# A change to a kernel

A Trainium2 kernel in Tile for eight cores. Each change is traced through the code before it is run; then its result is given, and at the end why.

## The inputs

From the reference program:

~~~python
kernel_name = 'mk_seq_postln_d1_jaxref_r4_67778f'
~~~

The reference program's inputs, by name, type and shape, before any split over the cores:

~~~text
L0_attn_x: bfloat16 [8, 512, 256]
L0_attn_Wqkv: bfloat16 [256, 768]
L0_attn_Wo: bfloat16 [256, 256]
L0_attn_bo: bfloat16 [256]
L0_ffn_ln1_w: bfloat16 [256]
L0_ffn_ln1_b: bfloat16 [256]
L0_ffn_w_qkv: bfloat16 [256, 768]
L0_ffn_w_proj: bfloat16 [256, 256]
L0_ffn_ln2_w: bfloat16 [256]
L0_ffn_ln2_b: bfloat16 [256]
L0_ffn_gate_w: bfloat16 [256, 8]
L0_ffn_gate_b: bfloat16 [8]
L0_ffn_w1: bfloat16 [8, 256, 1024]
L0_ffn_w2: bfloat16 [8, 1024, 256]
~~~

## The kernel

This version passes the check below. Parts that the changes do not touch are left out, as marked.

~~~python
import math
import numpy as np
import concourse.bass as bass
from concourse import mybir
A = mybir.ActivationFunctionType
ALU = mybir.AluOpType
AX = mybir.AxisListType
BF = mybir.dt.bfloat16
FP = mybir.dt.float16
F32 = mybir.dt.float32
I32 = mybir.dt.int32
T, D, H, HD, E, HID = 512, 256, 16, 16, 8, 1024
NT = T // 128
CORES = ("core_a", "core_b", "hbm")
def input_shard_spec():
    return {"L0_attn_x": (CORES, None, None)}
def _tables():
    half = HD // 2
    inv = 1.0 / 10000.0 ** (np.arange(half, dtype=np.float32) / np.float32(half))
    tok = np.arange(T, dtype=np.float32).reshape(128, NT).T.reshape(-1)
    ang = tok[None, :] * inv[:, None]
    c, s = np.cos(ang), np.sin(ang)
    ct = np.concatenate([c, c], 0)
    st = np.concatenate([-s, s], 0)
    return np.concatenate([np.tile(ct, (8, 1)), np.tile(st, (8, 1))], 1).astype(np.float32)
def kernel(tc, ins, outs):
    nc = tc.nc
    p = np.arange(128)
    blk = (p[:, None] // 16 == p[None, :] // 16).astype(np.float32)
    tri = (p[:, None] < p[None, :]).astype(np.float32)
    eye = np.eye(128, dtype=np.float32)
    mask = np.stack([(p // 16) % 2 == 0, (p // 16) % 2 == 1], 1).astype(np.float32)
    rev = np.tile(E - np.arange(E, dtype=np.float32), (128, 1))
    pj = p[:, None] + 128.0 * np.arange(4)[None, :]
    rope_d = nc.inline_tensor(_tables().astype(mybir.dt.np(BF)), name="rope_d")
    mats_d = nc.inline_tensor(np.concatenate([eye, blk, tri], 1).astype(mybir.dt.np(BF)), name="mats_d")
    eyef_d = nc.inline_tensor(np.concatenate([eye, mask, rev, pj], 1).astype(np.float32), name="eyef_d")
    iota_d = nc.inline_tensor(np.concatenate([np.tile(1.0 + np.arange(T), (128, 1)), eye], 1).astype(np.float16), name="iota_d")
    EPS = 1e-5
    with tc.sbuf_pool(name="w", bufs=1) as wp:
        mats = wp.tile([128, 3, 128], BF, name="mats")
        nc.sync.dma_start(out=mats[:, 0:2], in_=mats_d[:, 0:256].rearrange("p (a b) -> p a b", a=2))
        x = wp.tile([128, NT, D], BF, name="x")
        xv = ins["L0_attn_x"][0].rearrange("(p t) d -> p t d", t=NT)
        nc.scalar.dma_start(out=x[:, 0:2], in_=xv[:, 0:2])
        wqkv = wp.tile([128, 2, 3 * D], BF, name="wqkv")
        wv = ins["L0_attn_Wqkv"][:, :].rearrange("(k p) n -> p k n", p=128)
        nc.sync.dma_start(out=wqkv[:, :, 0:512], in_=wv[:, :, 0:512])
        identb, blkones, trib = mats[:, 0, :], mats[:, 1, :], mats[:, 2, :]
        rope = wp.tile([128, 2, T], BF, name="rope")
        nc.scalar.dma_start(out=x[:, 2:4], in_=xv[:, 2:4])
        nc.sync.dma_start(out=rope[:], in_=rope_d[:].rearrange("p (a b) -> p a b", a=2))
        eyef = wp.tile([128, 142], F32, name="eyef")
        nc.scalar.dma_start(out=eyef[:], in_=eyef_d[:])
        identf, revc, pjc = eyef[:, 0:128], eyef[:, 130:138], eyef[:, 138:142]
        nc.sync.dma_start(out=wqkv[:, :, 512:768], in_=wv[:, :, 512:768])
        nc.sync.dma_start(out=mats[:, 2], in_=mats_d[:, 256:384])
        iotah = wp.tile([128, T + 128], FP, name="iotah")
        nc.sync.dma_start(out=iotah[:], in_=iota_d[:])
        iota, eyeh = iotah[:, 0:T], iotah[:, T:T + 128]
        wo = wp.tile([128, 2, D], BF, name="wo")
        nc.sync.dma_start(out=wo[:], in_=ins["L0_attn_Wo"][:, :].rearrange("(k p) n -> p k n", p=128))
        bo = wp.tile([128, D], BF, name="bo")
        nc.sync.dma_start(out=bo[:], in_=ins["L0_attn_bo"][:].rearrange("(o n) -> o n", o=1).to_broadcast([128, D]))
        lnrow = wp.tile([8, 128], BF, name="lnrow")
        for i, n in enumerate(("ln1_w", "ln1_b", "ln2_w", "ln2_b")):
            nc.sync.dma_start(out=lnrow[2 * i:2 * i + 2, :], in_=ins["L0_ffn_" + n][:].rearrange("(k p) -> k p", p=128))
        wqkv2 = wp.tile([128, 2, 3 * D], BF, name="wqkv2")
        nc.sync.dma_start(out=wqkv2[:], in_=ins["L0_ffn_w_qkv"][:, :].rearrange("(k p) n -> p k n", p=128))
        wpj = wp.tile([128, 2, D], BF, name="wpj")
        nc.sync.dma_start(out=wpj[:], in_=ins["L0_ffn_w_proj"][:, :].rearrange("(k p) n -> p k n", p=128))
        gw = wp.tile([128, 2, E], BF, name="gw")
        nc.sync.dma_start(out=gw[:], in_=ins["L0_ffn_gate_w"][:, :].rearrange("(k p) n -> p k n", p=128))
        gb = wp.tile([1, E], BF, name="gb")
        nc.sync.dma_start(out=gb[:], in_=ins["L0_ffn_gate_b"][:].rearrange("(o n) -> o n", o=1))
        w1 = wp.tile([128, E, 2, HID], BF, name="w1")
        w2 = wp.tile([128, E, 8, D], BF, name="w2")
# ... lines 78 to 81 left out
        eps = wp.tile([128, 2], F32, name="eps")
        nc.vector.memset(eps[:, 0:1], 1e-6)
        nc.vector.memset(eps[:, 1:2], EPS)
        mhalf = wp.tile([128, 4], F32, name="mhalf")
        nc.gpsimd.memset(mhalf[:], -0.5)
        onesr = wp.tile([1, 128], BF, name="onesr")
        nc.vector.memset(onesr[:], 1.0)
        onesb = wp.tile([128, 128], BF, name="onesb")
        nc.gpsimd.memset(onesb[:], 1.0)
        onesh = wp.tile([128, 128], FP, name="onesh")
        nc.gpsimd.memset(onesh[:], 1.0)
        onesm = wp.tile([128, 128], FP, name="onesm")
        nc.gpsimd.memset(onesm[:], 1.0 / D)
        one8 = wp.tile([128, E], F32, name="one8")
        nc.gpsimd.memset(one8[:], 1.0)
        cz = wp.tile([128, E + 1], F32, name="cz")
        nc.gpsimd.memset(cz[:], 0.0)
        vaug1, vaug2 = [], []
        for h in range(2):
            v_ = wp.tile([128, 2, H, 17], BF, name=f"vaug1_{h}")
            nc.gpsimd.memset(v_[:, :, :, 16:17], 1.0)
            vaug1.append(v_)
        for h in range(2):
            v_ = wp.tile([128, 2, H, 17], FP, name=f"vaug2_{h}")
            nc.gpsimd.memset(v_[:, :, :, 16:17], 1.0)
            vaug2.append(v_)
        wsw = wp.tile([128, 2, 2, 16, 2, 8], BF, name="wsw")
        wv4 = wqkv[:, :, 0:512].rearrange("p k (s h c i) -> p k s h c i", s=2, c=2, i=8)
        def swap(m, eng):
            hs = slice(8 * m, 8 * m + 8)
            for k in range(2):
                for c in range(2):
                    eng.tensor_copy(wsw[:, k, :, hs, c, :], wv4[:, k, :, hs, 1 - c, :])
        xb = wp.tile([128, NT, D], FP, name="xb")
# ... lines 116 to 119 left out
        def forward(safe):
            a_cm, r_cm = tc.sbuf_pool(name="a", bufs=1), tc.sbuf_pool(name="r", bufs=3)
            ap = a_cm.__enter__()
            rp = r_cm.__enter__()
            rsum = ap.tile([128, 2, NT, H], F32, name="rsum")
            QUADS = [(m, par) for m in range(2) for par in range(2)]
            at_cm = tc.sbuf_pool(name="at", bufs=1)
            atp = at_cm.__enter__()
            x1 = atp.tile([128, NT, D], F32, name="x1")
            x2 = ap.tile([128, NT, D], F32, name="x2")
            x3 = ap.tile([128, NT, D], F32, name="x3")
            z2h = [ap.tile([128, 2, D], FP, name=f"z2h{h}") for h in range(2)]
            lnc = ap.tile([128, 8], F32, name="lnc")
            hT = [atp.tile([128, 2, 256], FP, name=f"hT{h}") for h in range(2)]
            xT = [atp.tile([128, 2, 256], BF, name=f"xT{h}") for h in range(2)]
            O1 = [atp.tile([128, 2, D], BF, name=f"O1_{h}") for h in range(2)]
            O2 = [atp.tile([128, 2, D], FP, name=f"O2_{h}") for h in range(2)]
            KQ = [[atp.tile([128, 2, 256], BF, name=f"k1_{m}{h}") for h in range(2)] for m in range(2)]
            KT = [[KQ[m][h][:, 0] for h in range(2)] for m in range(2)]
            QT = [[[atp.tile([128, 256], BF, name=f"q1_{m}{c}{h}") for h in range(2)] for c in range(2)] for m in range(2)]
            KT2 = [[atp.tile([128, 256], FP, name=f"k2_{m}{h}") for h in range(2)] for m in range(2)]
            QT2 = [[[atp.tile([128, 256], FP, name=f"q2_{m}{c}{h}") for h in range(2)] for c in range(2)] for m in range(2)]
            x1g = ap.tile([128, NT, E], F32, name="x1g")
            good = ap.tile([128, 5], F32, name="good")
            ghl = ap.tile([128, 2, 2, E], FP, name="ghl")
            cbt = ap.tile([128, E], F32, name="cbt")
            wg = ap.tile([128, 2, 2, E], FP, name="wg")
            ohb = ap.tile([128, NT, E], BF, name="ohb")
            yts = [ap.tile([128, 2, T], BF, name=f"yt{i}") for i in range(3)]
            for i in range(3):
                nc.gpsimd.memset(yts[i][:], 0.0)
            ps_cm = tc.psum_pool(name="ps", bufs=3)
            psp = ps_cm.__enter__()
            pm_cm = tc.psum_pool(name="pm", bufs=1)
            pmp = pm_cm.__enter__()
            def misc(shape, dt=F32):
                return pmp.tile(shape, dt, tag="m", name="m", bufs=1)
            def one(tag, shape, dt=F32):
                return (psp if tag == "s" else pmp).tile(shape, dt, tag=tag, name=tag, **({} if tag == "s" else {"bufs": 1}))
            def scores(KT, QT, ai, m, par, qh, kp):
                ss = [psp.tile([128, 2, 2, 256], F32, tag="s", name="s") for _ in range(2)]
                for kk in range(2):
                    for g in range(4):
                        r = slice(32 * g, 32 * g + 32)
                        nc.tensor.matmul(ss[g // 2][:, g % 2, kk, :], KT[m][kp][r, kk * 128:(kk + 1) * 128], QT[m][par][qh][r, :], start=True, stop=True)
                out = []
                for u in range(2):
                    P = atp.tile([128, 2, 2, 256], BF, tag="P", name="P", bufs=18)
                    nc.scalar.activation(P[:], ss[u][:], A.Exp, scale=0.25)
                    out.append(P)
                return out
            def values(Ps, V, O, ai, m, par, qh):
                last = ai == 1 and qh == 1 and m == 1 and par == 1
                av = one("av", [128, 2, 4, 17])
                rec = rp.tile([128, 2, 4], F32, tag="rec", name="rec")
                Ov = O[qh][:].rearrange("p t (m g c i) -> p t m g c i", m=2, c=2, i=16)
# ... lines 176 to 192 left out
            def rsqrt(outp, inp):
                nc.gpsimd.tensor_tensor(outp, inp, mhalf[:, 0:inp.shape[1]], ALU.pow)
            def stats(mv, src):
                st = rp.tile([128, 6], F32, tag="st", name="st")
                nc.vector.bn_stats(st[:], src)
                nc.vector.bn_aggr(mv, st[:])
            def norm(out, src, mv, r):
                nc.vector.tensor_scalar(out, src, mv, r, ALU.subtract, ALU.mult)
            def xtr(h, tag):
                m_ = one(tag, [128, 2, 2, 128], BF)
                for k in range(2):
                    for t in range(2):
                        nc.tensor.transpose(m_[:, k, t, :], x[:, 2 * h + t, k * 128:(k + 1) * 128], identb)
                nc.vector.tensor_copy(xT[h][:].rearrange("p a b -> p (a b)"), m_[:].rearrange("p k a b -> p (k a b)"))
            def prep(m, h, ta, tb):
# ... lines 208 to 215 left out
                sq = rp.tile([128, 2, 256], BF, tag="sq", name="sq")
                if m == 0:
                    nc.scalar.activation(sq[:], pA[:], A.Square)
                tt = rp.tile([128, 2, 2, 256], BF, tag="tt", name="tt")
                nc.vector.tensor_tensor(tt[:, 1], pB[:], rc[1], ALU.mult)
                nc.vector.tensor_tensor(tt[:, 0], pA[:], rc[0], ALU.mult)
                q = rp.tile([128, 2, 256], BF, tag="q", name="q")
# ... lines 223 to 227 left out
                l = rp.tile([128, 2, 256], F32, tag="l", name="l")
                nc.scalar.activation(l[:], ms[:], A.Ln, bias=eps[:, 0:1])
                rr = rp.tile([128, 2, 256], BF, tag="rr", name="rr")
# ... lines 231 to 236 left out
            def vproj(h):
                mv_ = one(("m", "av")[h], [128, 2, D])
                for t in range(2):
                    for k in range(2):
                        nc.tensor.matmul(mv_[:, t, :], xT[h][:, k, t * 128:(t + 1) * 128], wqkv[:, k, 512:768], start=(k == 0), stop=(k == 1))
                nc.vector.tensor_copy(vaug1[h][:, :, :, 0:16], mv_[:].rearrange("p t (h i) -> p t h i", h=H))
            def gate_prep():
# ... lines 244 to 250 left out
                wt = rp.tile([128, 2, 2, 128], BF, tag="wt", name="wt", bufs=1)
                nc.vector.tensor_copy(wt[:], mt[:])
                gp = rp.tile([128, 2, 2, E], F32, tag="gp", name="gp", bufs=1)
# ... lines 254 to 256 left out
                gh = rp.tile([128, 2, 2, 2, E], FP, tag="gh", name="gh", bufs=1)
# ... lines 258 to 266 left out
                gpp = rp.tile([128, 2, E], F32, tag="gpp", name="gpp", bufs=1)
# ... lines 268 to 279 left out
            def vproj2(qh, tag):
                mv_ = one(tag, [128, 2, D])
                for tt in range(2):
                    for k in range(2):
                        nc.tensor.matmul(mv_[:, tt, :], hT[qh][:, k, tt * 128:(tt + 1) * 128], wqkv2[:, k, 512:768], start=(k == 0), stop=(k == 1))
                nc.vector.tensor_copy(vaug2[qh][:, :, :, 0:16], mv_[:].rearrange("p t (h i) -> p t h i", h=H))
            def post1(qh):
# ... lines 287 to 295 left out
                oT = rp.tile([128, 2, 2, 128], BF, tag="oT", name="oT")
# ... lines 297 to 301 left out
                mv = rp.tile([128, 2, 2], F32, tag="mv", name="mv")
                for tt in range(2):
                    stats(mv[:, tt, :], u[:, tt, :])
                vv = rp.tile([128, 4], F32, tag="vv", name="vv")
                rs = rp.tile([128, 4], F32, tag="rs", name="rs")
# ... lines 307 to 310 left out
                z = rp.tile([128, 2, D], FP, tag="z", name="z")
# ... lines 312 to 336 left out
            def x1gate(qh):
# ... lines 338 to 344 left out
                xf = rp.tile([128, 2, 2, 2, 128], FP, tag="xf", name="xf", bufs=1)
# ... lines 346 to 354 left out
            def post2(qh):
                t0 = 2 * qh
                mv = rp.tile([128, 2, 2], F32, tag="mv", name="mv")
                rs = rp.tile([128, 4], F32, tag="rs", name="rs")
                def project(oT, u, lp, tt):
                    for k in range(2):
                        nc.tensor.matmul(u, oT(k), wpj[:, k, :], start=(k == 0), stop=(k == 1))
                    for i, (k, c) in enumerate(((0, 0), (1, 0), (0, 1), (1, 1))):
                        nc.tensor.matmul(lp[:, tt, :], oT(k), wg[:, c, k, :], start=(i == 0), stop=(i == 3))
                def resid(u, tt):
                    nc.vector.tensor_tensor(x2[:, t0 + tt, :], u, x1[:, t0 + tt, :], ALU.add)
                    stats(mv[:, tt, :], x2[:, t0 + tt, :])
                def finite():
                    if not safe:
                        nc.vector.tensor_scalar(good[:, 3 + qh:4 + qh], mv[:, 0, 1:2], mv[:, 1, 1:2], 1e30, ALU.add, ALU.is_lt)
                if qh == 0:
# ... lines 371 to 374 left out
                    oT = rp.tile([128, 2, 2, 128], FP, tag="oT2", name="oT2")
# ... lines 376 to 384 left out
                    vv = rp.tile([128, 4], F32, tag="vv", name="vv")
                    nc.gpsimd.tensor_scalar(vv[:, 0:2], mv[:, :, 1], EPS, None, ALU.add)
                    rsqrt(rs[:, 0:2], vv[:, 0:2])
                else:
                    oTs = []
                    for tt in range(2):
                        mo = psp.tile([128, 2, 128], FP, tag="s", name="s")
                        for k in range(2):
                            nc.tensor.transpose(mo[:, k, :], O2[qh][:, tt, k * 128:(k + 1) * 128], eyeh)
                        oTt = rp.tile([128, 2, 128], FP, tag=f"oT2{tt}", name=f"oT2{tt}", bufs=1)
# ... lines 395 to 401 left out
                    for tt in range(2):
                        u = psp.tile([128, D], F32, tag="s", name="s")
                        project(lambda k: oTs[tt][:, k, :], u[:], lp, tt)
                        us.append(u)
                    for tt in range(2):
                        resid(us[tt][:], tt)
                    finite()
                    yield
                    lv = rp.tile([128, 2], F32, tag="lv", name="lv", bufs=1)
                    nc.scalar.activation(lv[:], mv[:, :, 1], A.Ln, bias=eps[:, 1:2])
                    nc.scalar.activation(rs[:, 0:2], lv[:], A.Exp, scale=-0.5)
                l1 = rp.tile([128, 2, E], F32, tag="l1", name="l1")
                nc.vector.tensor_tensor(l1[:], lp[:], x1g[:, t0:t0 + 2, :], ALU.add)
                lg = rp.tile([128, 2, E], F32, tag="lg", name="lg")
                for tt in range(2):
                    nc.vector.scalar_tensor_tensor(lg[:, tt, :], l1[:, tt, :], rs[:, tt:tt + 1], cbt[:], ALU.mult, ALU.add)
                mx = rp.tile([128, 2], F32, tag="mx", name="mx")
                nc.vector.tensor_reduce(mx[:], lg[:], AX.X, ALU.max)
                oh = rp.tile([128, 2, E], F32, tag="oh", name="oh")
                for tt in range(2):
                    nc.vector.scalar_tensor_tensor(oh[:, tt, :], lg[:, tt, :], mx[:, tt:tt + 1], revc, ALU.is_ge, ALU.mult)
                mi = rp.tile([128, 2], F32, tag="mi", name="mi")
                nc.vector.tensor_reduce(mi[:], oh[:], AX.X, ALU.max)
                nc.vector.tensor_tensor(ohb[:, t0:t0 + 2, :], revc.unsqueeze(1).to_broadcast([128, 2, E]), mi[:].unsqueeze(2).to_broadcast([128, 2, E]), ALU.is_equal)
                if qh == 0:
                    for tt in range(2):
                        norm(z2h[qh][:, tt, :], x2[:, t0 + tt, :], mv[:, tt, 0:1], rs[:, tt:tt + 1])
                else:
                    nmr = rp.tile([128, 2], F32, tag="nmr", name="nmr", bufs=1)
                    nc.vector.scalar_tensor_tensor(nmr[:], mv[:, :, 0], -1.0, rs[:, 0:2], ALU.mult, ALU.mult)
                    for tt in range(2):
                        nc.scalar.activation(z2h[qh][:, tt, :], x2[:, t0 + tt, :], A.Identity, bias=nmr[:, tt:tt + 1], scale=rs[:, tt:tt + 1])
                nc.gpsimd.tensor_tensor(x3[:, t0:t0 + 2, :], x2[:, t0:t0 + 2, :], x1[:, t0:t0 + 2, :], ALU.add)
                yield
            def sane(i, part):
                n = part.shape[1]
                ge = rp.tile([128, 4 * H], F32, tag="ge", name="ge", bufs=2)
                nc.vector.tensor_scalar(ge[:, 0:n], part, 1e-30, None, ALU.is_ge)
                nc.vector.scalar_tensor_tensor(ge[:, 0:n], part, 1e34, ge[:, 0:n], ALU.is_le, ALU.mult)
                nc.vector.tensor_reduce(good[:, i:i + 1], ge[:, 0:n], AX.X, ALU.min)
            def attend_max(ai):
                K_, Q_, V_, O_ = (KT, KT2)[ai], (QT, QT2)[ai], (vaug1, vaug2)[ai], (O1, O2)[ai]
                for h in range(H):
                    m, g, par = h // 8, (h % 8) // 2, h % 2
                    r = slice(32 * g, 32 * g + 32)
                    for half in range(2):
                        S = psp.tile([128, 2, 2, 256], F32, tag="s", name="s")
                        for tt in range(2):
                            for kp in range(2):
                                nc.tensor.matmul(S[:, tt, kp, :], Q_[m][par][half][r, tt * 128:(tt + 1) * 128], K_[m][kp][r, :], start=True, stop=True)
                        mx = rp.tile([128, 2, 2], F32, tag="smx", name="smx", bufs=2)
                        nc.vector.tensor_reduce(mx[:, 0, :], S[:].rearrange("p t a b -> p t (a b)"), AX.X, ALU.max)
                        nc.vector.tensor_scalar(mx[:, 1, :], mx[:, 0, :], -0.25, None, ALU.mult)
                        P = atp.tile([128, 2, 2, 256], BF, tag="P", name="P", bufs=18)
# ... lines 456 to 462 left out
                        PTs = atp.tile([128, 2, 2, 256], BF, tag="P", name="P", bufs=18)
# ... lines 464 to 469 left out
                        rec = rp.tile([128, 2], F32, tag="srec", name="srec", bufs=2)
                        nc.vector.reciprocal(rec[:], av[:, :, 16])
                        nc.vector.tensor_tensor(O_[half][:, :, h * 16:(h + 1) * 16], av[:, :, 0:16], rec[:].unsqueeze(2).to_broadcast([128, 2, 16]), ALU.mult)
            def drain(*gens):
                for g in gens:
                    for _ in g:
                        pass
            ET = mybir.EngineType
# ... lines 478 to 483 left out
            U = [(0, m, par, qh) for qh in range(2) for m, par in QUADS] + [(1, m, par, qh) for qh in range(2) for m, par in QUADS]
# ... lines 485 to 488 left out
            def pair(n):
                u, kp = order[n]
                ai, m, par, qh = U[u]
                Ps.setdefault(u, []).append(scores((KT, KT2)[ai], (QT, QT2)[ai], ai, m, par, qh, kp))
            AVG = {}
            def av(u):
                if u not in AVG:
                    ai, m, par, qh = U[u]
                    AVG[u] = values(Ps[u], (vaug1, vaug2)[ai], (O1, O2)[ai], ai, m, par, qh)
                return AVG[u]
            def step(g, n=1):
                for _ in range(n):
                    next(g, None)
# ... lines 502 to 513 left out
            else:
# ... lines 515 to 535 left out
                for n in range(32):
                    pair(n)
                    for f in fill[n]:
# ... lines 539 to 542 left out
                        elif isinstance(f, int):
                            step(av(f))
                        else:
                            step(*f)
                    if n == 28:
# ... lines 548 to 550 left out
            if not safe:
                ms_cm.__exit__(None, None, None)
                bk_cm.__exit__(None, None, None)
            mm_cm = tc.manual_schedule(engines={ET.PE, ET.DVE, ET.Activation, ET.Pool})
            mm_cm.__enter__()
            mc = misc([128, NT + 1, E])
            nc.tensor.matmul(mc[:, 0, :], trib, ohb[:, 0, :], start=True, stop=True)
            nc.tensor.matmul(mc[:, 1:5, :], onesb[:], ohb[:, 0:1, :].to_broadcast([128, 4, E]), start=True, stop=False)
            nc.tensor.matmul(mc[:, 2:5, :], onesb[:], ohb[:, 1:2, :].to_broadcast([128, 3, E]), start=False, stop=False)
            nc.tensor.matmul(mc[:, 1, :], trib, ohb[:, 1, :], start=False, stop=False)
            nc.tensor.matmul(mc[:, 3:5, :], onesb[:], ohb[:, 2:3, :].to_broadcast([128, 2, E]), start=False, stop=False)
            nc.tensor.matmul(mc[:, 4, :], onesb[:], ohb[:, 3, :], start=False, stop=False)
            nc.tensor.matmul(mc[:, 2, :], trib, ohb[:, 2, :], start=False, stop=False)
            nc.tensor.matmul(mc[:, 3, :], trib, ohb[:, 3, :], start=False, stop=True)
            nc.scalar.preload_act_table_set("gelu_apprx_tanh_and_others")
            cnt = ap.tile([1, E], I32, name="cnt")
            nc.vector.tensor_scalar(cnt[:], mc[0:1, NT, :], 1.0, None, ALU.max)
            posE = ap.tile([128, NT, E], F32, name="posE")
            nc.vector.scalar_tensor_tensor(posE[:], mc[:, 0:NT, :], 1.0, ohb[:], ALU.add, ALU.mult)
            nc.vector.tensor_copy(cz[:, 1:E + 1], mc[:, NT, :])
            pm_cm.__exit__(None, None, None)
            ps_cm.__exit__(None, None, None)
            at_cm.__exit__(None, None, None)
            mo_cm = tc.sbuf_pool(name="mo", bufs=1)
            mop = mo_cm.__enter__()
            def counts(eng, et):
                return nc.values_load_multi_w_load_instructions(cnt[0:1, :], engines=[et], min_val=1, max_val=T, skip_runtime_bounds_check_because="a count of one-hot rows clamped to 1..T")[1]
            def shapes(eng, vals, dims, o=0):
                rs_ = [eng.shape_register(o + i) for i in range(E)]
                for i in range(0, E, 4):
                    eng.move_shape(rs_[i:i + 4], [dims(v) for v in vals[i:i + 4]])
                return rs_
            srP = shapes(nc.tensor, counts(nc.tensor, ET.PE), lambda v: [(1, v)])
            ca = counts(nc.scalar, ET.Activation)
            srB = shapes(nc.scalar, ca, lambda v: [(1, v)])
            srA = shapes(nc.scalar, ca, lambda v: [(1, v), (T, 2)], E)
            cv = counts(nc.vector, ET.DVE)
            srV = shapes(nc.vector, cv, lambda v: [(1, v)])
            ys = mop.tile([128, 2, 2 * T], BF, name="ys")
            W = 2 * D
            obs = [mop.tile([128, W + 2 * h], BF, name=f"ob{h}") for h in range(2)]
            if safe:
                nc.vector.memset(obs[1][:, W:W + 2], 0.0)
            PT = mop.tile([128, NT, T], BF, name="PT")
            p2_cm = tc.psum_pool(name="p2", bufs=1)
            pp = p2_cm.__enter__()
            er_cm = tc.sbuf_pool(name="er", bufs=2)
            er = er_cm.__enter__()
            hbs, xss, Pes = {}, {}, {}
            def onehot(e, ts=range(NT)):
                if e not in Pes:
                    Pes[e] = er.tile([128, NT, T], BF, tag="Pe", name="Pe", bufs=3)
                for t in ts:
                    nc.vector.tensor_scalar(Pes[e][:, t, :].shape_from_register(srV[e]), iota.shape_from_register(srV[e]), posE[:, t, e:e + 1], None, ALU.is_equal)
            def dispatch(e):
                xs = er.tile([128, 2, T], BF, tag="xs", name="xs")
                for k in range(2):
                    xp = pp.tile([128, T], F32, tag="xp", name="xp", bufs=2)
                    for t in range(NT):
                        nc.tensor.matmul(xp[:].shape_from_register(srP[e]), z2h[t // 2][:, t % 2, k * 128:(k + 1) * 128], Pes[e][:, t, :].shape_from_register(srP[e]), start=(t == 0), stop=(t == NT - 1))
                    if k == 0:
                        nc.vector.tensor_scalar(xs[:, k, :].shape_from_register(srV[e]), xp[:].shape_from_register(srV[e]), lnc[:, 4 + k:5 + k], lnc[:, 6 + k:7 + k], ALU.mult, ALU.add)
                    else:
                        nc.scalar.activation(xs[:, k, :].shape_from_register(srB[e]), xp[:].shape_from_register(srB[e]), A.Identity, bias=lnc[:, 6 + k:7 + k], scale=lnc[:, 4 + k:5 + k])
                xss[e] = xs
            def up(e, mps):
                if e not in hbs:
                    hbs[e] = er.tile([128, 8, T], BF, tag="hb", name="hb")
                for mp in mps:
                    hp = pp.tile([128, 2, T], F32, tag="hp", name="hp", bufs=2)
                    for mi_ in range(2):
                        mt = 2 * mp + mi_
                        for k in range(2):
                            nc.tensor.matmul(hp[:, mi_, :].shape_from_register(srP[e]), w1[:, e, k, mt * 128:(mt + 1) * 128], xss[e][:, k, :].shape_from_register(srP[e]), start=(k == 0), stop=(k == 1))
                    nc.scalar.activation(hbs[e][:, 2 * mp:2 * mp + 2, :].shape_from_register(srA[e]), hp[:].shape_from_register(srA[e]), A.Gelu_apprx_tanh)
            def down(e):
                for d in range(2):
                    yp = pp.tile([128, T], F32, tag="yp", name="yp", bufs=2)
                    for kh in range(8):
                        nc.tensor.matmul(yp[:].shape_from_register(srP[e]), w2[:, e, kh, d * 128:(d + 1) * 128], hbs[e][:, kh, :].shape_from_register(srP[e]), start=(kh == 0), stop=(kh == 7))
                    if d == 0:
                        nc.vector.tensor_copy(yts[e % 3][:, d, :].shape_from_register(srV[e]), yp[:].shape_from_register(srV[e]))
                    else:
                        nc.scalar.activation(yts[e % 3][:, d, :].shape_from_register(srB[e]), yp[:].shape_from_register(srB[e]), A.Identity)
                if e < E - 2:
                    nc.gpsimd.tensor_copy(ys[:, :, bass.ds(bases[e], T)], yts[e % 3][:])
                else:
                    nc.vector.tensor_copy(ys[:, :, bass.ds(basesV[e], T)], yts[e % 3][:])
            def load_bases(et):
                return nc.values_load_multi_w_load_instructions(basei[0:1, :], engines=[et], min_val=0, max_val=T, skip_runtime_bounds_check_because="a partial sum of the counts of T rows")[1]
            onehot(0)
            onehot(1, (0, 1))
            dispatch(0)
            onehot(1, (2, 3))
            base = ap.tile([128, E], F32, name="base")
            nc.vector.tensor_tensor_scan(base[:], one8[:], cz[:, 0:E], 0.0, ALU.mult, ALU.add)
            basei = ap.tile([1, E], I32, name="basei")
            nc.vector.tensor_copy(basei[:], base[0:1, :])
            x3h = mop.tile([128, NT, D], FP, name="x3h")
            nc.gpsimd.tensor_copy(x3h[:], x3[:])
            bm1 = ap.tile([128, E], F32, name="bm1")
            nc.gpsimd.tensor_scalar(bm1[:], base[:], -1.0, None, ALU.add)
            sl8 = mop.tile([128, NT, E], F32, name="sl8")
            nc.gpsimd.tensor_tensor(sl8[:], posE[:], bm1[:].unsqueeze(1).to_broadcast([128, NT, E]), ALU.add)
            nc.gpsimd.tensor_tensor(sl8[:], sl8[:], ohb[:], ALU.mult)
            slot = mop.tile([128, NT], F32, name="slot")
            dg = mop.tile([128, NT, 128], FP, name="dg")
            slb = mop.tile([128, T], FP, name="slb")
            gm = mop.tile([128, 1], BF, name="gm")
            for e in range(E):
                up(e, (0, 1))
                if e + 2 < E:
                    onehot(e + 2)
                if e + 1 < E:
                    dispatch(e + 1)
                up(e, (2, 3))
                if e == 0:
                    bases = load_bases(ET.Pool)
                if e == 5:
                    basesV = load_bases(ET.DVE)
                if e > 0:
                    down(e - 1)
                if e == 1:
                    nc.vector.tensor_reduce(slot[:], sl8[:], AX.X, ALU.add)
                    for t in range(NT):
                        nc.gpsimd.tensor_scalar(dg[:, t, :], eyeh, slot[:, t:t + 1], None, ALU.mult)
                    if not safe:
                        nc.vector.tensor_reduce(gm[:], good[:], AX.X, ALU.min)
                if e == 2:
                    mb = pp.tile([128, T], F32, tag="xp", name="xp", bufs=2)
                    nc.tensor.matmul(mb[:], onesh[:], dg[:].rearrange("p a b -> p (a b)"), start=True, stop=True)
                    nc.scalar.copy(slb[:], mb[:])
                if e in (3, 4, 5, 6):
                    j = e - 3
                    nc.vector.tensor_scalar(PT[:, j, :], slb[:], pjc[:, j:j + 1], None, ALU.is_equal)
                if e == 3 and not safe:
                    gs = pp.tile([128, T], F32, tag="xp", name="xp", bufs=2)
                    nc.tensor.matmul(gs[:, 0:2], onesb[:], gm[:].to_broadcast([128, 2]), start=True, stop=True)
                    nc.vector.tensor_scalar(obs[1][:, W:W + 2], gs[:, 0:2], 127.5, None, ALU.is_lt)
            down(E - 1)
            er_cm.__exit__(None, None, None)
            p2_cm.__exit__(None, None, None)
            nc.scalar.preload_act_table_set("natural_log_exp_and_others")
            p3_cm = tc.psum_pool(name="p3", bufs=4)
            pp = p3_cm.__enter__()
            ev = [mop.tile([128, 8, W + 2 * h], BF, name=f"ev{h}") for h in range(2)]
            yy = [mop.tile([128, D], BF, name=f"yy{j}") for j in range(NT)]
            ytr = []
            for j in range(NT):
                y = pp.tile([128, 2, 128], BF, tag="c", name="c")
                for d in range(2):
                    nc.tensor.transpose(y[:, d, :], ys[:, d, j * 128:(j + 1) * 128], identb)
                ytr.append(y)
                (nc.vector.tensor_copy if j % 2 == 0 else nc.scalar.copy)(yy[j][:], y[:].rearrange("p a b -> p (a b)"))
            us = [pp.tile([128, D], F32, tag="cc", name="cc") for t in range(NT)]
            for t in range(NT):
                nc.tensor.matmul(us[t][:], eyeh, x3h[:, t, :], start=True, stop=False)
            mv = mop.tile([128, NT, 2], F32, name="mvf")
            rs = mop.tile([128, NT], F32, name="rsf")
            lv = mop.tile([128, NT], F32, name="lvf")
            nmr = mop.tile([128, NT], F32, name="nmrf")
            def combine(t):
                for j in range(NT):
                    nc.tensor.matmul(us[t][:], PT[:, j, t * 128:(t + 1) * 128], yy[j][:], start=False, stop=(j == NT - 1))
                stats(mv[:, t, :], us[t][:])
            def finish(hf):
                a, b = 2 * hf, 2 * hf + 1
                nc.scalar.activation(lv[:, a:a + 2], mv[:, a:a + 2, 1], A.Ln, bias=eps[:, 1:2])
                nc.scalar.activation(rs[:, a:a + 2], lv[:, a:a + 2], A.Exp, scale=-0.5)
                nc.vector.scalar_tensor_tensor(nmr[:, b:b + 1], mv[:, b, 0:1], -1.0, rs[:, b:b + 1], ALU.mult, ALU.mult)
                norm(obs[hf][:, 0:D], us[a][:], mv[:, a, 0:1], rs[:, a:a + 1])
                nc.scalar.activation(obs[hf][:, D:W], us[b][:], A.Identity, bias=nmr[:, b:b + 1], scale=rs[:, b:b + 1])
# ... lines 723 to 745 left out
        bad = wp.tile([1, 1], I32, name="bad")
# ... lines 747 to 751 left out
~~~

## The check

Each version is built for the chip and then run in the instruction-level simulator with its race detector on. The run must end, and the outputs must be finite and agree with the reference within bounds. A version can fail by a data race, a semaphore race, a deadlock, NaN or inf, wrong values, a read of memory that it has not written, or a refusal by the build. The simulator fills memory that was never written with NaN and refuses most reads of bytes that still belong to an earlier tile. Tile gives a tile its slot at its first write; tiles of one tag take their slots in the order in which the code first writes them, while other ready work may be reordered; a deadlock over slots is found when the kernel is built.

## Change 1, to the kernel above

~~~diff
--- before.py
+++ after.py
@@ -35,7 +35,7 @@
     rope_d = nc.inline_tensor(_tables().astype(mybir.dt.np(BF)), name="rope_d")
     mats_d = nc.inline_tensor(np.concatenate([eye, blk, tri], 1).astype(mybir.dt.np(BF)), name="mats_d")
     eyef_d = nc.inline_tensor(np.concatenate([eye, mask, rev, pj], 1).astype(np.float32), name="eyef_d")
-    iota_d = nc.inline_tensor(np.concatenate([np.tile(1.0 + np.arange(T), (128, 1)), eye], 1).astype(np.float16), name="iota_d")
+    iota_d = nc.inline_tensor(np.concatenate([np.tile(0.0 + np.arange(T), (128, 1)), eye], 1).astype(np.float16), name="iota_d")
     EPS = 1e-5
     with tc.sbuf_pool(name="w", bufs=1) as wp:
         mats = wp.tile([128, 3, 128], BF, name="mats")
@@ -145,9 +145,7 @@
             cbt = ap.tile([128, E], F32, name="cbt")
             wg = ap.tile([128, 2, 2, E], FP, name="wg")
             ohb = ap.tile([128, NT, E], BF, name="ohb")
-            yts = [ap.tile([128, 2, T], BF, name=f"yt{i}") for i in range(3)]
-            for i in range(3):
-                nc.gpsimd.memset(yts[i][:], 0.0)
+            ohl = ap.tile([128, NT, E], BF, name="ohl")
             ps_cm = tc.psum_pool(name="ps", bufs=3)
             psp = ps_cm.__enter__()
             pm_cm = tc.psum_pool(name="pm", bufs=1)
@@ -423,6 +421,7 @@
                 mi = rp.tile([128, 2], F32, tag="mi", name="mi")
                 nc.vector.tensor_reduce(mi[:], oh[:], AX.X, ALU.max)
                 nc.vector.tensor_tensor(ohb[:, t0:t0 + 2, :], revc.unsqueeze(1).to_broadcast([128, 2, E]), mi[:].unsqueeze(2).to_broadcast([128, 2, E]), ALU.is_equal)
+                nc.vector.tensor_tensor(ohl[:, t0:t0 + 2, :], revc.unsqueeze(1).to_broadcast([128, 2, E]), mi[:].unsqueeze(2).to_broadcast([128, 2, E]), ALU.is_lt)
                 if qh == 0:
                     for tt in range(2):
                         norm(z2h[qh][:, tt, :], x2[:, t0 + tt, :], mv[:, tt, 0:1], rs[:, tt:tt + 1])
@@ -548,147 +547,133 @@
                         sane(0, rsum[:, 0].rearrange("p t h -> p (t h)"))
                         sane(1, rsum[:, 1, 0:2, :].rearrange("p t h -> p (t h)"))
                 sane(2, rsum[:, 1, 2:4, :].rearrange("p t h -> p (t h)"))
+            mc = misc([128, NT + 2, E])
+            def spread(w, oh, t, a, b, **kw):
+                nc.tensor.matmul(mc[:, a:b, :], w, oh[:, t:t + 1, :].to_broadcast([128, b - a, E]), **kw)
+            for t in range(NT):
+                spread(onesb[:], ohl, t, 0, NT + 1, start=(t == 0), stop=False)
+                if t == 0:
+                    spread(onesb[:], ohb, t, NT + 1, NT + 2, start=True, stop=False)
+                spread(onesb[:], ohb, t, t + 2, NT + (1 if t == 0 else 2), start=False, stop=False)
+                spread(trib, ohb, t, t + 1, t + 2, start=False, stop=(t == NT - 1))
             if not safe:
                 ms_cm.__exit__(None, None, None)
                 bk_cm.__exit__(None, None, None)
             mm_cm = tc.manual_schedule(engines={ET.PE, ET.DVE, ET.Activation, ET.Pool})
             mm_cm.__enter__()
-            mc = misc([128, NT + 1, E])
-            nc.tensor.matmul(mc[:, 0, :], trib, ohb[:, 0, :], start=True, stop=True)
-            nc.tensor.matmul(mc[:, 1:5, :], onesb[:], ohb[:, 0:1, :].to_broadcast([128, 4, E]), start=True, stop=False)
-            nc.tensor.matmul(mc[:, 2:5, :], onesb[:], ohb[:, 1:2, :].to_broadcast([128, 3, E]), start=False, stop=False)
-            nc.tensor.matmul(mc[:, 1, :], trib, ohb[:, 1, :], start=False, stop=False)
-            nc.tensor.matmul(mc[:, 3:5, :], onesb[:], ohb[:, 2:3, :].to_broadcast([128, 2, E]), start=False, stop=False)
-            nc.tensor.matmul(mc[:, 4, :], onesb[:], ohb[:, 3, :], start=False, stop=False)
-            nc.tensor.matmul(mc[:, 2, :], trib, ohb[:, 2, :], start=False, stop=False)
-            nc.tensor.matmul(mc[:, 3, :], trib, ohb[:, 3, :], start=False, stop=True)
-            nc.scalar.preload_act_table_set("gelu_apprx_tanh_and_others")
-            cnt = ap.tile([1, E], I32, name="cnt")
-            nc.vector.tensor_scalar(cnt[:], mc[0:1, NT, :], 1.0, None, ALU.max)
-            posE = ap.tile([128, NT, E], F32, name="posE")
-            nc.vector.scalar_tensor_tensor(posE[:], mc[:, 0:NT, :], 1.0, ohb[:], ALU.add, ALU.mult)
-            nc.vector.tensor_copy(cz[:, 1:E + 1], mc[:, NT, :])
+            first = ap.tile([1, 1], FP, name="first")
+            nc.scalar.activation(first[:], z2h[1][0:1, 1, 0:1], A.Gelu_apprx_tanh)
+            sl8 = ap.tile([128, NT, E], F32, name="sl8")
+            nc.vector.tensor_tensor(sl8[:], mc[:, 1:NT + 1, :], ohb[:], ALU.mult)
+            slot = ap.tile([128, NT], F32, name="slot")
+            nc.vector.tensor_reduce(slot[:], sl8[:], AX.X, ALU.add)
+            cnt = ap.tile([1, 2, E], I32, name="cnt")
+            nc.vector.tensor_scalar(cnt[:, 0, :], mc[0:1, NT + 1, :], 1.0, None, ALU.max)
+            nc.vector.tensor_copy(cnt[:, 1, :], mc[0:1, 0, :])
             pm_cm.__exit__(None, None, None)
             ps_cm.__exit__(None, None, None)
             at_cm.__exit__(None, None, None)
             mo_cm = tc.sbuf_pool(name="mo", bufs=1)
             mop = mo_cm.__enter__()
-            def counts(eng, et):
-                return nc.values_load_multi_w_load_instructions(cnt[0:1, :], engines=[et], min_val=1, max_val=T, skip_runtime_bounds_check_because="a count of one-hot rows clamped to 1..T")[1]
-            def shapes(eng, vals, dims, o=0):
-                rs_ = [eng.shape_register(o + i) for i in range(E)]
+            def loads(et, row, lo):
+                return nc.values_load_multi_w_load_instructions(cnt[0:1, row, :], engines=[et], min_val=lo, max_val=T, skip_runtime_bounds_check_because="counts of T rows and their partial sums")[1]
+            def shapes(eng, vals, dims):
+                rs_ = [eng.shape_register(i) for i in range(E)]
                 for i in range(0, E, 4):
                     eng.move_shape(rs_[i:i + 4], [dims(v) for v in vals[i:i + 4]])
                 return rs_
-            srP = shapes(nc.tensor, counts(nc.tensor, ET.PE), lambda v: [(1, v)])
-            ca = counts(nc.scalar, ET.Activation)
-            srB = shapes(nc.scalar, ca, lambda v: [(1, v)])
-            srA = shapes(nc.scalar, ca, lambda v: [(1, v), (T, 2)], E)
-            cv = counts(nc.vector, ET.DVE)
-            srV = shapes(nc.vector, cv, lambda v: [(1, v)])
-            ys = mop.tile([128, 2, 2 * T], BF, name="ys")
             W = 2 * D
             obs = [mop.tile([128, W + 2 * h], BF, name=f"ob{h}") for h in range(2)]
+            ys = mop.tile([128, 2, 2 * T], BF, name="ys")
+            xs = mop.tile([128, 2, 2 * T], BF, name="xs")
+            nc.gpsimd.memset(xs[:, :, T:2 * T], 0.0)
+            yts = [mop.tile([128, 2, T], BF, name=f"yt{i}") for i in range(3)]
+            xe = [mop.tile([128, 2, T], BF, name=f"xe{e}") for e in range(E)]
+            x3h = mop.tile([128, NT, D], FP, name="x3h")
+            nc.gpsimd.tensor_copy(x3h[:], x3[:])
+            gm = mop.tile([128, 1], BF, name="gm")
+            Pf = [mop.tile([128, T], BF, name=f"Pf{t}") for t in range(NT)]
+            dg = [mop.tile([128, 2, 128], FP, name=f"dg{t}") for t in range(2)]
+            slb = mop.tile([128, T], FP, name="slb")
+            PT = mop.tile([128, NT, T], BF, name="PT")
+            px_cm = tc.psum_pool(name="px", bufs=1)
+            px = px_cm.__enter__()
+            xp = [px.tile([128, T], F32, name=f"xp{k}") for k in range(2)]
+            mb = px.tile([128, T], F32, name="mb")
+            gs = px.tile([128, 2], F32, name="gs")
+            for t in range(NT):
+                nc.vector.tensor_scalar(Pf[t][:], iota, slot[:, t:t + 1], None, ALU.is_equal)
+                if t < 2:
+                    nc.scalar.activation(dg[0][:, t, :], eyeh, A.Identity, scale=slot[:, t:t + 1])
+                else:
+                    nc.gpsimd.tensor_scalar(dg[1][:, t - 2, :], eyeh, slot[:, t:t + 1], None, ALU.mult)
+                for k in range(2):
+                    nc.tensor.matmul(xp[k][:], z2h[t // 2][:, t % 2, k * 128:(k + 1) * 128], Pf[t][:], start=(t == 0), stop=(t == NT - 1))
             if safe:
                 nc.vector.memset(obs[1][:, W:W + 2], 0.0)
-            PT = mop.tile([128, NT, T], BF, name="PT")
+            else:
+                nc.vector.tensor_reduce(gm[:], good[:], AX.X, ALU.min)
+            srA = shapes(nc.scalar, loads(ET.Activation, 0, 1), lambda v: [(1, v), (T, 2)])
+            baseV = loads(ET.DVE, 1, 0)
+            nc.vector.tensor_scalar(xs[:, 0, 0:T], xp[0][:], lnc[:, 4:5], lnc[:, 6:7], ALU.mult, ALU.add)
+            nc.scalar.activation(xs[:, 1, 0:T], xp[1][:], A.Identity, bias=lnc[:, 7:8], scale=lnc[:, 5:6])
+            srP = shapes(nc.tensor, loads(ET.PE, 0, 1), lambda v: [(1, v)])
+            for h in range(2):
+                nc.tensor.matmul(mb[:, h * 256:(h + 1) * 256], onesh[:], dg[h][:].rearrange("p a b -> p (a b)"), start=True, stop=True)
+            def slices(*es):
+                for e in es:
+                    nc.vector.tensor_copy(xe[e][:], xs[:, :, bass.ds(baseV[e], T)])
+            slices(0, 1)
+            nc.vector.tensor_copy(slb[:], mb[:])
+            if not safe:
+                nc.tensor.matmul(gs[:], onesb[:], gm[:].to_broadcast([128, 2]), start=True, stop=True)
+                nc.vector.tensor_scalar(obs[1][:, W:W + 2], gs[:], 127.5, None, ALU.is_lt)
+            slices(2)
+            srV = shapes(nc.vector, loads(ET.DVE, 0, 1), lambda v: [(1, v)])
+            px_cm.__exit__(None, None, None)
             p2_cm = tc.psum_pool(name="p2", bufs=1)
             pp = p2_cm.__enter__()
-            er_cm = tc.sbuf_pool(name="er", bufs=2)
-            er = er_cm.__enter__()
-            hbs, xss, Pes = {}, {}, {}
-            def onehot(e, ts=range(NT)):
-                if e not in Pes:
-                    Pes[e] = er.tile([128, NT, T], BF, tag="Pe", name="Pe", bufs=3)
-                for t in ts:
-                    nc.vector.tensor_scalar(Pes[e][:, t, :].shape_from_register(srV[e]), iota.shape_from_register(srV[e]), posE[:, t, e:e + 1], None, ALU.is_equal)
-            def dispatch(e):
-                xs = er.tile([128, 2, T], BF, tag="xs", name="xs")
-                for k in range(2):
-                    xp = pp.tile([128, T], F32, tag="xp", name="xp", bufs=2)
-                    for t in range(NT):
-                        nc.tensor.matmul(xp[:].shape_from_register(srP[e]), z2h[t // 2][:, t % 2, k * 128:(k + 1) * 128], Pes[e][:, t, :].shape_from_register(srP[e]), start=(t == 0), stop=(t == NT - 1))
-                    if k == 0:
-                        nc.vector.tensor_scalar(xs[:, k, :].shape_from_register(srV[e]), xp[:].shape_from_register(srV[e]), lnc[:, 4 + k:5 + k], lnc[:, 6 + k:7 + k], ALU.mult, ALU.add)
-                    else:
-                        nc.scalar.activation(xs[:, k, :].shape_from_register(srB[e]), xp[:].shape_from_register(srB[e]), A.Identity, bias=lnc[:, 6 + k:7 + k], scale=lnc[:, 4 + k:5 + k])
-                xss[e] = xs
+            hp, yp = [], []
+            hp.append(pp.tile([128, 2, T], F32, name="hp0"))
+            for d in range(2):
+                yp.append(pp.tile([128, T], F32, name=f"yp{d}"))
+            for i in range(1, 3):
+                hp.append(pp.tile([128, 2, T], F32, name=f"hp{i}"))
+            hb = [mop.tile([128, 8, T], BF, name=f"hb{i}") for i in range(3)]
+            for y_ in yts:
+                nc.gpsimd.memset(y_[:], 0.0)
+            baseG = loads(ET.Pool, 1, 0)
             def up(e, mps):
-                if e not in hbs:
-                    hbs[e] = er.tile([128, 8, T], BF, tag="hb", name="hb")
                 for mp in mps:
-                    hp = pp.tile([128, 2, T], F32, tag="hp", name="hp", bufs=2)
+                    h = hp[(4 * e + mp) % 3]
                     for mi_ in range(2):
                         mt = 2 * mp + mi_
                         for k in range(2):
-                            nc.tensor.matmul(hp[:, mi_, :].shape_from_register(srP[e]), w1[:, e, k, mt * 128:(mt + 1) * 128], xss[e][:, k, :].shape_from_register(srP[e]), start=(k == 0), stop=(k == 1))
-                    nc.scalar.activation(hbs[e][:, 2 * mp:2 * mp + 2, :].shape_from_register(srA[e]), hp[:].shape_from_register(srA[e]), A.Gelu_apprx_tanh)
-            def down(e):
-                for d in range(2):
-                    yp = pp.tile([128, T], F32, tag="yp", name="yp", bufs=2)
-                    for kh in range(8):
-                        nc.tensor.matmul(yp[:].shape_from_register(srP[e]), w2[:, e, kh, d * 128:(d + 1) * 128], hbs[e][:, kh, :].shape_from_register(srP[e]), start=(kh == 0), stop=(kh == 7))
-                    if d == 0:
-                        nc.vector.tensor_copy(yts[e % 3][:, d, :].shape_from_register(srV[e]), yp[:].shape_from_register(srV[e]))
+                            nc.tensor.matmul(h[:, mi_, :].shape_from_register(srP[e]), w1[:, e, k, mt * 128:(mt + 1) * 128], xe[e][:, k, :].shape_from_register(srP[e]), start=(k == 0), stop=(k == 1))
+                    nc.scalar.activation(hb[e % 3][:, 2 * mp:2 * mp + 2, :].shape_from_register(srA[e]), h[:].shape_from_register(srA[e]), A.Gelu_apprx_tanh)
+            def down(e, d):
+                for kh in range(8):
+                    nc.tensor.matmul(yp[d][:].shape_from_register(srP[e]), w2[:, e, kh, d * 128:(d + 1) * 128], hb[e % 3][:, kh, :].shape_from_register(srP[e]), start=(kh == 0), stop=(kh == 7))
+                nc.vector.tensor_copy(yts[e % 3][:, d, :].shape_from_register(srV[e]), yp[d][:].shape_from_register(srV[e]))
+                if d == 1:
+                    if e < E - 2:
+                        nc.gpsimd.tensor_copy(ys[:, :, bass.ds(baseG[e], T)], yts[e % 3][:])
                     else:
-                        nc.scalar.activation(yts[e % 3][:, d, :].shape_from_register(srB[e]), yp[:].shape_from_register(srB[e]), A.Identity)
-                if e < E - 2:
-                    nc.gpsimd.tensor_copy(ys[:, :, bass.ds(bases[e], T)], yts[e % 3][:])
+                        nc.vector.tensor_copy(ys[:, :, bass.ds(baseV[e], T)], yts[e % 3][:])
+            up(0, range(4))
+            for e in range(E):
+                if e + 1 < E:
+                    up(e + 1, (0, 1))
+                    if e + 3 < E:
+                        slices(e + 3)
+                    down(e, 0)
+                    up(e + 1, (2, 3))
+                    down(e, 1)
+                    if e < NT:
+                        nc.vector.tensor_scalar(PT[:, e, :], slb[:], pjc[:, e:e + 1], None, ALU.is_equal)
                 else:
-                    nc.vector.tensor_copy(ys[:, :, bass.ds(basesV[e], T)], yts[e % 3][:])
-            def load_bases(et):
-                return nc.values_load_multi_w_load_instructions(basei[0:1, :], engines=[et], min_val=0, max_val=T, skip_runtime_bounds_check_because="a partial sum of the counts of T rows")[1]
-            onehot(0)
-            onehot(1, (0, 1))
-            dispatch(0)
-            onehot(1, (2, 3))
-            base = ap.tile([128, E], F32, name="base")
-            nc.vector.tensor_tensor_scan(base[:], one8[:], cz[:, 0:E], 0.0, ALU.mult, ALU.add)
-            basei = ap.tile([1, E], I32, name="basei")
-            nc.vector.tensor_copy(basei[:], base[0:1, :])
-            x3h = mop.tile([128, NT, D], FP, name="x3h")
-            nc.gpsimd.tensor_copy(x3h[:], x3[:])
-            bm1 = ap.tile([128, E], F32, name="bm1")
-            nc.gpsimd.tensor_scalar(bm1[:], base[:], -1.0, None, ALU.add)
-            sl8 = mop.tile([128, NT, E], F32, name="sl8")
-            nc.gpsimd.tensor_tensor(sl8[:], posE[:], bm1[:].unsqueeze(1).to_broadcast([128, NT, E]), ALU.add)
-            nc.gpsimd.tensor_tensor(sl8[:], sl8[:], ohb[:], ALU.mult)
-            slot = mop.tile([128, NT], F32, name="slot")
-            dg = mop.tile([128, NT, 128], FP, name="dg")
-            slb = mop.tile([128, T], FP, name="slb")
-            gm = mop.tile([128, 1], BF, name="gm")
-            for e in range(E):
-                up(e, (0, 1))
-                if e + 2 < E:
-                    onehot(e + 2)
-                if e + 1 < E:
-                    dispatch(e + 1)
-                up(e, (2, 3))
-                if e == 0:
-                    bases = load_bases(ET.Pool)
-                if e == 5:
-                    basesV = load_bases(ET.DVE)
-                if e > 0:
-                    down(e - 1)
-                if e == 1:
-                    nc.vector.tensor_reduce(slot[:], sl8[:], AX.X, ALU.add)
-                    for t in range(NT):
-                        nc.gpsimd.tensor_scalar(dg[:, t, :], eyeh, slot[:, t:t + 1], None, ALU.mult)
-                    if not safe:
-                        nc.vector.tensor_reduce(gm[:], good[:], AX.X, ALU.min)
-                if e == 2:
-                    mb = pp.tile([128, T], F32, tag="xp", name="xp", bufs=2)
-                    nc.tensor.matmul(mb[:], onesh[:], dg[:].rearrange("p a b -> p (a b)"), start=True, stop=True)
-                    nc.scalar.copy(slb[:], mb[:])
-                if e in (3, 4, 5, 6):
-                    j = e - 3
-                    nc.vector.tensor_scalar(PT[:, j, :], slb[:], pjc[:, j:j + 1], None, ALU.is_equal)
-                if e == 3 and not safe:
-                    gs = pp.tile([128, T], F32, tag="xp", name="xp", bufs=2)
-                    nc.tensor.matmul(gs[:, 0:2], onesb[:], gm[:].to_broadcast([128, 2]), start=True, stop=True)
-                    nc.vector.tensor_scalar(obs[1][:, W:W + 2], gs[:, 0:2], 127.5, None, ALU.is_lt)
-            down(E - 1)
-            er_cm.__exit__(None, None, None)
+                    down(e, 0)
+                    down(e, 1)
             p2_cm.__exit__(None, None, None)
             nc.scalar.preload_act_table_set("natural_log_exp_and_others")
             p3_cm = tc.psum_pool(name="p3", bufs=4)
~~~

### Trace

1. The hunks in order.
   - `iota_d`: values 0..511 instead of 1..512.
   - `yts` leave pool "a"; a new `ohl` [128,4,8] BF joins it.
   - post2 adds an `is_lt` compare that writes `ohl`.
   - Before the first `ms_cm.__exit__`, `mc = misc([128, NT + 2, E])` is built by `spread` from `ohl` and `ohb`, in PSUM tag "m".
   - The tail drops `posE`, `cz`, `base` and the per-expert one-hots. It adds `sl8`, `slot`, `cnt` [1,2,8], `Pf`, `dg`, `xs`, `xe`, PSUM pool "px" (xp0, xp1, mb, gs), pool "p2" (hp0..2, yp0..1), `hb` and `yts` in "mo".
   - Register loads and shapes are reordered; the expert loop is rewritten.

2. The arithmetic meant by `ohl`. `revc` is E minus the expert index and `mi` is E minus the chosen expert, so `revc < mi` holds where the index is above the chosen expert. Summed over all tokens through `onesb`, column e counts tokens of experts below e: the base of e. Both post2 halves write `ohl` (t0 = 0 and 2), so all four rows exist before `mc` reads them. Rows of `mc`: row 0 the base, row t+1 base plus earlier tiles plus the `trib` rank, row 5 the total. The slot is then 0-based, matching the new `iota` and `pjc`. The plan is consistent.

3. PSUM space. `mc` is 6*8*4 = 192 bytes, in one bank. Pool "px" has four tiles of one bank each. Pool "p2" has three hp of 2*512*4 = 4096 bytes, six banks, plus two yp: eight banks exactly, after "px", "pm" and "ps" have exited. It fits.

4. Now the accumulation in `mc`, all in one 2 KiB bank and on all four quadrants (M = 128). Trip t = 0:
   - `spread(onesb[:], ohl, t, 0, NT + 1, start=(t == 0), stop=False)`: start=True, clears the bits of the bank, writes rows 0..4, sets their bits.
   - `spread(onesb[:], ohb, t, NT + 1, NT + 2, start=True, stop=False)`: a second start=True in the same bank. It writes row 5 only.
   - `spread(onesb[:], ohb, t, t + 2, NT + (1 if t == 0 else 2), start=False, ...)`: rows 2..4.
   - `spread(trib, ohb, t, t + 1, t + 2, ...)`: row 1, start=False.
   
   Question: does the second start leave rows 0..4 still accumulating? The Trainium skill's PSUM page states that a `first_mm` matmul clears the written-bits over the whole 2 KiB bank on the quadrants it writes, whichever bytes it writes, keeping the data; the next matmul without it then overwrites. All four matmuls are on TensorE, whose writes land in issue order. So after the second matmul rows 0..4 hold ohl tile 0 with clear bits.

5. Following that on. Rows 2..4: the `ohb` tile 0 product overwrites, and the ohl tile 0 part is gone. Row 1: `trib` on tile 0 overwrites, the same loss. Row 0: trip t = 1 issues `ohl` tile 1 on rows 0..4 with start=False; row 0's bits are clear, so tile 1 overwrites tile 0, while rows 1..4 add. Trip 2 adds ohl on rows 0..4 and ohb on rows 4..5, and `trib` on row 3. The last trip adds ohl, then ohb on row 5 (a=5, b=6), then `trib` on row 4. Row 5 ends right: set by its own start, then added to by tiles 1, 2 and 3. Rows 0..4 all lack tile 0's share of the base.

6. Does the old code share this pattern harmlessly? It started row 0 with `start=True, stop=True`, then rows 1..4 with another start, but never wrote row 0 again, so its cleared bits had no reader. In the new code the cleared rows are open groups. The difference is real.

7. Size of the error. With, for instance, 16 tokens of tile 0 on each expert, base[e] is short by 16e: expert 1 starts 16 slots too low, expert 7 112 too low. The counts in row 5 stay true. Hence ranges overlap: tokens of expert 0 and expert 1 share slots, `Pf` has two ones in one column, and `xp` holds the sum of two rows. `slot` has the same wrong value in `PT`, so tokens also get another token's output. All of it is finite.

8. Could the faulty base instead make an access out of bounds or unwritten? base stays in 0..512, since it only shrinks; `bass.ds(baseV[e], T)` in `xs` or `ys` of width 1024 stays inside. `xs` columns 512..1023 are memset by Pool and 0..511 written by DVE and ScalarE in full. Column 0 of row 0 is 0, so `ys` 0..511 is written whole by expert 0. Empty slots of `xp` get zeros. No unwritten read arises.

9. The expert loop. `slices(0, 1)`, `slices(2)`, then `slices(e + 3)` for e = 0..4 give all eight `xe`; up(e+1) reads an `xe` sliced at trip e-2 or earlier. `hp` index (4e+mp) % 3: up(0) uses 0,1,2,0, whose fourth waits for the ScalarE read of the first; no later instruction is needed for it. Trip 3: up(4) writes hb[1], last read by down(1), already earlier on PE. Last trip: down(7,0), down(7,1) alone. `yts[e % 3]` is memset on Pool before its first partial write; the Pool copy of trip e precedes reuse at e+3, and Tile places that wait. No cycle is seen.

10. Other operands. `dg[1]` on Pool reads SBUF only (`eyeh`, `slot`); PSUM reads of `mc`, `xp`, `mb`, `gs` are on DVE and ScalarE, one PSUM tensor each. `sl8` pairs `mc` with SBUF `ohb`. `cnt` row 1 and row 0 are written before the register loads. `first` is a [1,1] Gelu on `z2h[1]`, written by post2. `slb` exists before `PT` at e = 0. `lnc` comes from left-out gate_prep lines; its use is as before.

11. Weighing. Every printed place beside `mc` closes. The second start at t = 0 is met on every schedule, on a strictly ordered engine, and takes tile 0 out of all base offsets. It raises no hardware error. The forecast is finite outputs that disagree with the reference.

Verdict before the run: it gives wrong values (chance of passing: 10 in 100).

### Result

The version was refused by the build.

~~~text
ValueError: Not enough space for pool "mo" with 86.21875 kb per partition, max_allocated=0 in MemoryType.SB. There was 71.71875 kb per partition left
Pool allocated at kernel.py:635
~~~

## Trying a fix

The message asks 86.21875 kb for pool "mo" with 71.71875 kb left: 14.5 kb too much. Per partition, `xe` takes 16 kb, `hb` 24, `ev` likely counted with it 16.03, `yts` 6, and the rest fills the total. Before the change, `hb` and the expert inputs lay in pool "er" with two buffers each; now eight `xe` and three `hb` stay in "mo" to its end. A repair must free 14.5 kb. `slices(e + 3)` follows every `up(e)`, so three `xe` serve; `up(e + 2)` follows `down(e, 1)`, so two `hb` serve. That frees 18 kb without touching `ev`, whose use is left out. Steps 4 and 5 found a second fault, the second start inside the bank of `mc`; the totals therefore get their own bank, tag "av".

~~~diff
--- before.py
+++ after.py
@@ -548,12 +548,13 @@
                         sane(1, rsum[:, 1, 0:2, :].rearrange("p t h -> p (t h)"))
                 sane(2, rsum[:, 1, 2:4, :].rearrange("p t h -> p (t h)"))
-            mc = misc([128, NT + 2, E])
+            mc = misc([128, NT + 1, E])
+            tot = one("av", [128, E])
             def spread(w, oh, t, a, b, **kw):
                 nc.tensor.matmul(mc[:, a:b, :], w, oh[:, t:t + 1, :].to_broadcast([128, b - a, E]), **kw)
             for t in range(NT):
                 spread(onesb[:], ohl, t, 0, NT + 1, start=(t == 0), stop=False)
-                if t == 0:
-                    spread(onesb[:], ohb, t, NT + 1, NT + 2, start=True, stop=False)
-                spread(onesb[:], ohb, t, t + 2, NT + (1 if t == 0 else 2), start=False, stop=False)
+                nc.tensor.matmul(tot[:], onesb[:], ohb[:, t, :], start=(t == 0), stop=(t == NT - 1))
+                if t < NT - 1:
+                    spread(onesb[:], ohb, t, t + 2, NT + 1, start=False, stop=False)
                 spread(trib, ohb, t, t + 1, t + 2, start=False, stop=(t == NT - 1))
             if not safe:
@@ -569,5 +570,5 @@
             nc.vector.tensor_reduce(slot[:], sl8[:], AX.X, ALU.add)
             cnt = ap.tile([1, 2, E], I32, name="cnt")
-            nc.vector.tensor_scalar(cnt[:, 0, :], mc[0:1, NT + 1, :], 1.0, None, ALU.max)
+            nc.vector.tensor_scalar(cnt[:, 0, :], tot[0:1, :], 1.0, None, ALU.max)
             nc.vector.tensor_copy(cnt[:, 1, :], mc[0:1, 0, :])
             pm_cm.__exit__(None, None, None)
@@ -589,5 +590,5 @@
             nc.gpsimd.memset(xs[:, :, T:2 * T], 0.0)
             yts = [mop.tile([128, 2, T], BF, name=f"yt{i}") for i in range(3)]
-            xe = [mop.tile([128, 2, T], BF, name=f"xe{e}") for e in range(E)]
+            xe = [mop.tile([128, 2, T], BF, name=f"xe{i}") for i in range(3)]
             x3h = mop.tile([128, NT, D], FP, name="x3h")
             nc.gpsimd.tensor_copy(x3h[:], x3[:])
@@ -623,5 +624,5 @@
             def slices(*es):
                 for e in es:
-                    nc.vector.tensor_copy(xe[e][:], xs[:, :, bass.ds(baseV[e], T)])
+                    nc.vector.tensor_copy(xe[e % 3][:], xs[:, :, bass.ds(baseV[e], T)])
             slices(0, 1)
             nc.vector.tensor_copy(slb[:], mb[:])
@@ -640,5 +641,5 @@
             for i in range(1, 3):
                 hp.append(pp.tile([128, 2, T], F32, name=f"hp{i}"))
-            hb = [mop.tile([128, 8, T], BF, name=f"hb{i}") for i in range(3)]
+            hb = [mop.tile([128, 8, T], BF, name=f"hb{i}") for i in range(2)]
             for y_ in yts:
                 nc.gpsimd.memset(y_[:], 0.0)
@@ -650,9 +651,9 @@
                         mt = 2 * mp + mi_
                         for k in range(2):
-                            nc.tensor.matmul(h[:, mi_, :].shape_from_register(srP[e]), w1[:, e, k, mt * 128:(mt + 1) * 128], xe[e][:, k, :].shape_from_register(srP[e]), start=(k == 0), stop=(k == 1))
-                    nc.scalar.activation(hb[e % 3][:, 2 * mp:2 * mp + 2, :].shape_from_register(srA[e]), h[:].shape_from_register(srA[e]), A.Gelu_apprx_tanh)
+                            nc.tensor.matmul(h[:, mi_, :].shape_from_register(srP[e]), w1[:, e, k, mt * 128:(mt + 1) * 128], xe[e % 3][:, k, :].shape_from_register(srP[e]), start=(k == 0), stop=(k == 1))
+                    nc.scalar.activation(hb[e % 2][:, 2 * mp:2 * mp + 2, :].shape_from_register(srA[e]), h[:].shape_from_register(srA[e]), A.Gelu_apprx_tanh)
             def down(e, d):
                 for kh in range(8):
-                    nc.tensor.matmul(yp[d][:].shape_from_register(srP[e]), w2[:, e, kh, d * 128:(d + 1) * 128], hb[e % 3][:, kh, :].shape_from_register(srP[e]), start=(kh == 0), stop=(kh == 7))
+                    nc.tensor.matmul(yp[d][:].shape_from_register(srP[e]), w2[:, e, kh, d * 128:(d + 1) * 128], hb[e % 2][:, kh, :].shape_from_register(srP[e]), start=(kh == 0), stop=(kh == 7))
                 nc.vector.tensor_copy(yts[e % 3][:, d, :].shape_from_register(srV[e]), yp[d][:].shape_from_register(srV[e]))
                 if d == 1:
~~~

Pool "mo" falls by 18 kb to 68.21875 kb, under the 71.71875 kb left. Each reused buffer is written only after its last reader in code order, so the added waits close no cycle. `mc` now has one start in its bank, and `tot` has its own, so tile 0 keeps its share. Tag "av" already exists in pool "pm". Open risks are a later pool in left-out lines and a further fault behind the refusal. Chance of passing: 72 in 100.

The patched version passed the check.

The run confirms that the patched version builds and passes in the simulator; it was not run on a chip. Three `xe` and two `hb` cure the shortage. The patch gives up one private input per expert and the third `hb`, so `up(e + 2)` waits for readers in `down(e, ...)`. No run tested the `tot` hunk alone, so neither the second fault nor its cure is proven.

## Why change 1 failed

The deciding rule comes from the message: a pool must fit in what the open pools leave. "mo" has `bufs=1` and separately named tiles, so all of them count together, including `ev` and `yy`, which are first written after the expert loop. Before the change, "mo" and "er" together took 65,920 bytes per partition, because `hb` and `xs` rotated through two slots and `Pe` through three.

On a chip. The build refuses this version, so no program exists and nothing reaches a chip.

The trace in hindsight. No step added up SBUF. Step 3 is headed "PSUM space" and ends "It fits"; step 1 noted `hb` and `yts` moving to "mo" without counting a byte. No step asked whether the larger "mo" still fits once "er" is gone.

The printed shapes allow that sum. The loop and output tiles, "mo" plus "er", grow from 65,920 to 88,288 bytes per partition, while pool "a" gives back only 6,080, mostly the three `yts`. The room could also be estimated: the printed tiles of "w", "a" and "r", each rounded up to a multiple of 32 bytes, come to 139,520 bytes. Against the approximately 208 KiB usable that the Trainium skill gives on its SBUF page, that leaves 73,472.

Steps 4 to 7 describe a second fault which the build never reached, and which was never run by itself. By the PSUM rule that step 4 cites, the reading stands in the code. The patched version removes the second start from the bank of `mc` by giving the totals a tile of their own, so its pass does not show what the old accumulation would have done. Step 11's "Every printed place beside `mc` closes" was false, and so was its forecast of finite outputs, since no program was built.

To carry over. When a change adds tiles to a pool, for instance when it replaces a rotating pool with separately named tiles in a `bufs=1` pool, add up the new pool per partition and compare it with what the pools still open leave. A PSUM bank count does not stand in for that sum.
